# Q/K split pipeline of the projection phase reworked (split straight from PSUM, three store slots, lagged middle and low parts), softmax scale moved into the exponential, and late issue of the phase-three loads

A Trainium2 kernel in raw Bass, reviewed for correctness before it was run.

## The reference

~~~python
import numpy as np
import jax
import jax.numpy as jnp
def _softmax(x, axis=-1):
    return jax.nn.softmax(x, axis=axis)
def _gelu(x):
    return jax.nn.gelu(x, approximate=True)
def _silu(x):
    return jax.nn.silu(x)
def _sigmoid(x):
    return jax.nn.sigmoid(x)
def _layernorm(x, axis=-1, eps=1e-05):
    m = jnp.mean(x, axis=axis, keepdims=True)
    v = jnp.var(x, axis=axis, keepdims=True)
    return (x - m) / jnp.sqrt(v + eps)
def _scatter_add(tgt, idx, src, axis=0):
    return tgt.at[idx].add(src)
def _segment_sum(src, seg, n):
    return jax.ops.segment_sum(src, seg, n)
kernel_name = 'mk_sandwich_d1_jaxref_r8_29403e'
def setup_inputs(seed: int=0):
    np.random.seed(seed)
    _w = jnp.asarray
    def _L0_attn_setup():
        import jax, jax.numpy as jnp
        import numpy as np
        import math
        B, L, D, H = (32, 64, 512, 32)
        HD = D // H
        key = jax.random.key(seed)
        ks = jax.random.split(key, 9)
        s = 1.0 / math.sqrt(D)
        return {'x': jax.random.normal(ks[0], (B, L, D), jnp.float32), 'Wq': jax.random.normal(ks[1], (D, D), jnp.float32) * s, 'bq': jax.random.normal(ks[2], (D,), jnp.float32) * s, 'Wk': jax.random.normal(ks[3], (D, D), jnp.float32) * s, 'bk': jax.random.normal(ks[4], (D,), jnp.float32) * s, 'Wv': jax.random.normal(ks[5], (D, D), jnp.float32) * s, 'bv': jax.random.normal(ks[6], (D,), jnp.float32) * s, 'Wo': jax.random.normal(ks[7], (D, D), jnp.float32) * s, 'bo': jax.random.normal(ks[8], (D,), jnp.float32) * s}
    _L0_attn_in = _L0_attn_setup()
    def _L0_ffn_setup():
        import jax, jax.numpy as jnp
        import numpy as np
        THRESH_FACTOR = 0.7
        def _bitlinear(x, w, scale):
            w_abs = jnp.abs(w)
            thr = jnp.mean(w_abs) * THRESH_FACTOR
            wq = jnp.sign(w) * (w_abs > thr).astype(w.dtype)
            w_scaled = wq * scale
            return jnp.einsum('bsd,od->bso', x, w_scaled)
        key = jax.random.key(seed)
        k1, k2, k3, k4 = jax.random.split(key, 4)
        dim, hidden = (512, 2048)
        x = jax.random.normal(k1, (2, 256, dim), dtype=jnp.float32)
        gate_w = jax.random.normal(k2, (hidden, dim), dtype=jnp.float32) / np.sqrt(dim)
        up_w = jax.random.normal(k3, (hidden, dim), dtype=jnp.float32) / np.sqrt(dim)
        down_w = jax.random.normal(k4, (dim, hidden), dtype=jnp.float32) / np.sqrt(hidden)
        return {'x': x, 'gate_w': gate_w, 'gate_scale': jnp.ones((hidden, 1), jnp.float32), 'up_w': up_w, 'up_scale': jnp.ones((hidden, 1), jnp.float32), 'down_w': down_w, 'down_scale': jnp.ones((dim, 1), jnp.float32)}
    _L0_ffn_in = _L0_ffn_setup()
    _d = {'L0_attn_x': _L0_attn_in['x'], 'L0_attn_Wq': _L0_attn_in['Wq'], 'L0_attn_bq': _L0_attn_in['bq'], 'L0_attn_Wk': _L0_attn_in['Wk'], 'L0_attn_bk': _L0_attn_in['bk'], 'L0_attn_Wv': _L0_attn_in['Wv'], 'L0_attn_bv': _L0_attn_in['bv'], 'L0_attn_Wo': _L0_attn_in['Wo'], 'L0_attn_bo': _L0_attn_in['bo'], 'L0_ffn_gate_w': _L0_ffn_in['gate_w'], 'L0_ffn_gate_scale': _L0_ffn_in['gate_scale'], 'L0_ffn_up_w': _L0_ffn_in['up_w'], 'L0_ffn_up_scale': _L0_ffn_in['up_scale'], 'L0_ffn_down_w': _L0_ffn_in['down_w'], 'L0_ffn_down_scale': _L0_ffn_in['down_scale']}
    _x0 = _d['L0_attn_x']
    _d['L0_attn_x'] = jax.random.normal(jax.random.fold_in(jax.random.key(seed), 1), (2, 512, 512), dtype=_x0.dtype)
    del _x0
    return _d
def reference(L0_attn_x, L0_attn_Wq, L0_attn_bq, L0_attn_Wk, L0_attn_bk, L0_attn_Wv, L0_attn_bv, L0_attn_Wo, L0_attn_bo, L0_ffn_gate_w, L0_ffn_gate_scale, L0_ffn_up_w, L0_ffn_up_scale, L0_ffn_down_w, L0_ffn_down_scale):
    def _L0_attn_ref(x, Wq, bq, Wk, bk, Wv, bv, Wo, bo):
        import jax, jax.numpy as jnp
        import numpy as np
        import math
        B, L, D, H = (32, 64, 512, 32)
        HD = D // H
        b, l, d = x.shape
        h, hd = (H, HD)
        q = (x @ Wq.T + bq).reshape(b, l, h, hd).transpose(0, 2, 1, 3)
        k = (x @ Wk.T + bk).reshape(b, l, h, hd).transpose(0, 2, 1, 3)
        v = (x @ Wv.T + bv).reshape(b, l, h, hd).transpose(0, 2, 1, 3)
        scores = jnp.einsum('bhqd,bhkd->bhqk', q, k) / math.sqrt(hd)
        causal = jnp.tril(jnp.ones((l, l), bool))
        scores = jnp.where(causal, scores, -jnp.inf)
        att = jax.nn.softmax(scores, axis=-1)
        out = jnp.einsum('bhqk,bhkd->bhqd', att, v)
        out = out.transpose(0, 2, 1, 3).reshape(b, l, d)
        return out @ Wo.T + bo
    def _L0_ffn_ref(x, gate_w, gate_scale, up_w, up_scale, down_w, down_scale):
        import jax, jax.numpy as jnp
        import numpy as np
        THRESH_FACTOR = 0.7
        def _bitlinear(x, w, scale):
            w_abs = jnp.abs(w)
            thr = jnp.mean(w_abs) * THRESH_FACTOR
            wq = jnp.sign(w) * (w_abs > thr).astype(w.dtype)
            w_scaled = wq * scale
            return jnp.einsum('bsd,od->bso', x, w_scaled)
        gate = _bitlinear(x, gate_w, gate_scale)
        up = _bitlinear(x, up_w, up_scale)
        hidden = jax.nn.silu(gate) * up
        out = _bitlinear(hidden, down_w, down_scale)
        return out
    x = L0_attn_x
    x = x + _layernorm(_L0_attn_ref(_layernorm(x, axis=-1), L0_attn_Wq, L0_attn_bq, L0_attn_Wk, L0_attn_bk, L0_attn_Wv, L0_attn_bv, L0_attn_Wo, L0_attn_bo), axis=-1)
    x = x + _layernorm(_L0_ffn_ref(_layernorm(x, axis=-1), L0_ffn_gate_w, L0_ffn_gate_scale, L0_ffn_up_w, L0_ffn_up_scale, L0_ffn_down_w, L0_ffn_down_scale), axis=-1)
    return x
_drawn_inputs = setup_inputs
def setup_inputs(seed=0):
    import zlib
    import numpy as np
    out = dict(_drawn_inputs(seed))
    spreads = {'L0_ffn_gate_scale': (1.0, 0.2),
     'L0_ffn_up_scale': (1.0, 0.2),
     'L0_ffn_down_scale': (1.0, 0.2)}
    factors = {}
    for name, (base, spread) in spreads.items():
        noise = np.random.default_rng([zlib.crc32(name.encode()), seed]).standard_normal(out[name].shape)
        drawn = base * np.exp(spread * noise) if base else spread * noise
        out[name] = jnp.asarray(drawn.astype(out[name].dtype))
    for name, factor in factors.items():
        out[name] = (out[name] * factor).astype(out[name].dtype)
    return out
~~~

## The kernel before

This version passed the check below.

Parts that the change does not touch are left out, as marked.

~~~python
from contextlib import ExitStack
import concourse.bass as bass
from concourse import mybir
F32 = mybir.dt.float32
F32R = mybir.dt.float32r
BF16 = mybir.dt.bfloat16
F16 = mybir.dt.float16
I32 = mybir.dt.int32
ALU = mybir.AluOpType
ACT = mybir.ActivationFunctionType
AX = mybir.AxisListType
P = 128
EPS = 1e-5
MASKED = -1e30
RSQRT_MAGIC = float(0x5F3759DF)
THRESH_FACTOR = 0.7
RUNS = ((0, 0, 3), (0, 1, 2), (0, 2, 1))
def wait(eng, sem, value):
    if isinstance(value, int) and value <= 0:
        return
    eng.wait_ge(sem, value)
def sandwich_block(nc, x, wqT, wkT, wvT, woT, bq, bk, bv, bo, gateT, upT, downT, gate_s, up_s, down_s, out):
    TOK, D = x.shape
    B = 2
    L = TOK // B
    H = 32
    HD = D // H
    KT = D // P
    TT = TOK // P
    LT = L // P
    HID = gateT.shape[2]
    HT = HID // P
    GH = 4
    NG = H // GH * B
    ROWS = sum(n for _, _, n in RUNS) * HD
    MROWS = ROWS + 2
    SLOTS = 4
    q_parts = nc.dram_tensor("q_parts", [H, 3 * HD, TOK], BF16, kind="Internal").ap()
    k_parts = nc.dram_tensor("k_parts", [H, 3 * HD, TOK], BF16, kind="Internal").ap()
    ctx = ExitStack()
    with ctx:
        def sb(name, shape, dt, stack=ctx):
            return stack.enter_context(nc.sbuf_tensor(name, shape, dt))
        def ps(name, shape, dt, stack):
            return stack.enter_context(nc.psum_tensor(name, shape, dt))
        def sem(name):
            return ctx.enter_context(nc.semaphore(name))
# ... lines 48 to 51 left out
        v_sb = sb("v_sb", [P, TT, D], F32)
        gate_t = sb("gate_t", [P, KT, HID], F16)
        up_t = sb("up_t", [P, KT, HID], F16)
        down_t16 = sb("down_t16", [P, HT, D], BF16)
        gs_n = sb("gs_n", [P, HT], F32)
        us_n = sb("us_n", [P, HT], F32)
        def rsqrt_steps(eng, link, var, y, tmp):
            w = tmp[:, 0, :]
            a = tmp[:, 1, :]
            link(eng.tensor_scalar(w, var, EPS, None, ALU.add))
            link(eng.tensor_scalar(a.bitcast(I32), w.bitcast(I32), 1, None, ALU.logical_shift_right))
            link(eng.tensor_scalar(y.bitcast(I32), a.bitcast(I32), -1.0, RSQRT_MAGIC, ALU.mult, ALU.add))
            for _ in range(3):
                link(eng.tensor_tensor(a, y, w, ALU.mult))
                link(eng.scalar_tensor_tensor(out=a, in0=a, scalar=-0.5, in1=y, op0=ALU.mult, op1=ALU.mult))
                link(eng.scalar_tensor_tensor(out=y, in0=a, scalar=1.5, in1=y, op0=ALU.add, op1=ALU.mult))
        ph = ExitStack()
        with ph:
            xs = sb("xs", [P, TT, D], F32, ph)
            xnT = sb("xnT", [P, KT, TOK], F32, ph)
            w_sb = [sb(f"w_{n}", [P, KT, D], F32, ph) for n in "qkv"]
            bq_sb = sb("bq_sb", [P, KT], F32, ph)
            bq4 = sb("bq4", [P, KT], F32, ph)
            bk_sb = sb("bk_sb", [P, KT], F32, ph)
            bv_sb = sb("bv_sb", [P, D], F32, ph)
            gs_sb = sb("gs_sb", [P, HT], F32, ph)
            us_sb = sb("us_sb", [P, HT], F32, ph)
            stats = sb("stats", [P, TT, 6], F32, ph)
            mv = sb("mv", [P, TT, 2], F32, ph)
            rstd = sb("rstd", [P, TT], F32, ph)
            rtmp = sb("rtmp", [P, 2, LT], F32, ph)
            full = sb("full", [P, 2, L], F32, ph)
            rest = sb("rest", [P, 2, L], F32, ph)
            parts = sb("parts", [P, 2, 3, L], BF16, ph)
            CH = 4
            CW = KT * HID // CH
            RAW = 7
            raw = sb("raw", [P, RAW, CW], F32, ph)
            above = sb("above", [P, CW], BF16, ph)
            junk = sb("junk", [P, CW], BF16, ph)
            asum = sb("asum", [P, 3 * CH], F32, ph)
            ones = sb("ones", [P, P], F32, ph)
            tot = sb("tot", [P, 3], F32, ph)
            thr = sb("thr", [P, 3], F32, ph)
            nthr = sb("nthr", [P, 3], F32, ph)
            turned = [ps(f"turned{i}", [P, L], F32, ph) for i in range(2)]
            proj = [ps(f"proj{i}", [P, L], F32, ph) for i in range(4)]
            abs_total = ps("abs_total", [P, CH], F32, ph)
            s_x = [sem(f"x_loaded{t}") for t in range(TT)]
            s_w = [sem(f"w_loaded{n}") for n in "qkv"]
            s_small = sem("small_loaded")
            s_raw = [sem(f"raw_loaded{i}") for i in range(RAW)]
            s_ident = sem("ident_made")
            s_ones = sem("ones_made")
            s_mask = sem("mask_made")
            s_link = sem("dve_link")
            s_bq4 = sem("bq4_made")
            s_xn = sem("x_normed")
            s_turn = sem("x_turned")
            s_xnT = sem("xnT_copied")
            s_proj = sem("proj_ready")
            s_full = sem("full_ready")
            s_hi = sem("high_ready")
            s_rest = sem("rest_ready")
            s_mid = sem("mid_ready")
            s_low = sem("low_ready")
            s_vev = sem("v_copied")
            s_parts = [sem(f"parts_stored{i}") for i in range(2)]
            s_asum = sem("abs_summed")
            s_abst = sem("abs_total_ready")
            s_thr = sem("thr_ready")
            s_above = sem("above_ready")
            s_tern = sem("ternary_ready")
            units = []
            for b in range(B):
                units += [("q", c, b) for c in range(KT)] + [("k", c, b) for c in range(KT)]
                units += [("v", b * LT + t, b) for t in range(LT)]
            qk_units = [u for u in units if u[0] != "v"]
            raw_src = [gateT, upT, downT.rearrange("p (a h) d -> p a (h d)", a=CH)]
            abs_after = {4 + int(1.4 * j): j for j in range(3 * CH)}
            block = ph.enter_context(nc.Block())
            @block.sync
            def _(sp):
                def load_x(t):
                    sp.dma_start(xs[:, t, :], x[t * P:(t + 1) * P, :]).then_inc(s_x[t], 16)
                for t in range(LT):
                    load_x(t)
                sp.dma_start(w_sb[0][:, :, :], wqT).then_inc(s_w[0], 16)
                sp.dma_start(bq_sb[:, :], bq).then_inc(s_small, 16)
                sp.dma_start(bk_sb[:, :], bk).then_inc(s_small, 16)
                sp.dma_start(bv_sb[:, :], bv).then_inc(s_small, 16)
                sp.dma_start(gs_sb[:, :], gate_s).then_inc(s_small, 16)
                sp.dma_start(us_sb[:, :], up_s).then_inc(s_small, 16)
                sp.dma_start(w_sb[1][:, :, :], wkT).then_inc(s_w[1], 16)
                for t in range(LT, TT):
                    load_x(t)
                sp.dma_start(w_sb[2][:, :, :], wvT).then_inc(s_w[2], 16)
                def load_raw(j):
                    wait(sp, s_tern, j - RAW + 1)
                    sp.dma_start(raw[:, j % RAW, :], raw_src[j // CH][:, j % CH, :]).then_inc(s_raw[j % RAW], 16)
                for j in range(RAW):
                    load_raw(j)
                later = list(range(RAW, 3 * CH))
                for n, (kind, c, b) in enumerate(qk_units):
                    sp.wait_ge(s_low, n + 1)
                    for part in range(3):
                        row = HD * (part if kind == "q" else 2 - part)
                        dst = (q_parts if kind == "q" else k_parts)[8 * c:8 * c + 8, row:row + HD, b * L:(b + 1) * L]
                        sp.dma_start(dst, parts[:, n % 2, part, :]).then_inc(s_parts[n % 2], 16)
                    if n >= 7 and later:
                        load_raw(later.pop(0))
                for j in later:
                    load_raw(j)
                for i in range(2):
                    sp.wait_ge(s_parts[i], 48 * len(qk_units) // 2)
            @block.gpsimd
            def _(pool):
                pool.memset(identf[:, :], 0.0).then_inc(s_ident, 1)
                pool.wait_ge(s_ident, 1)
                pool.affine_select(out=identf[:, :], in_=identf[:, :], compare_op=ALU.not_equal, fill=1.0,
                                   base=0, pattern=[[-1, P]], channel_multiplier=1).then_inc(s_ident, 1)
                pool.wait_ge(s_ident, 2)
                pool.tensor_copy(ident16[:, :], identf[:, :]).then_inc(s_ident, 1)
                pool.tensor_copy(identb[:, :], identf[:, :]).then_inc(s_ident, 1)
                pool.memset(ones[:, :], 1.0).then_inc(s_ones, 1)
                pool.memset(later_keys[:, :, :], 0.0).then_inc(s_mask, 1)
                pool.wait_ge(s_mask, 1)
# ... lines 179 to 181 left out
            def _(pe):
                pe.wait_ge(s_ident, 2)
                pe.wait_ge(s_ones, 1)
                def turn(t):
                    pe.wait_ge(s_xn, t // LT * LT + t % LT + 1)
                    wait(pe, s_xnT, t - 1)
                    for k in range(KT):
                        mm = pe.transpose(turned[t % 2][:, k * P:(k + 1) * P], xs[:, t, k * P:(k + 1) * P], identf[:, :])
                    mm.then_inc(s_turn, 1)
                def threshold_sum(m):
                    pe.wait_ge(s_asum, CH * (m + 1))
                    wait(pe, s_thr, m)
                    pe.matmul(abs_total[:, :], ones[:, :], asum[:, CH * m:CH * m + CH], start=True, stop=True).then_inc(s_abst, 1)
                sums = {8: 0, 14: 1, 20: 2}
                for t in range(LT):
                    turn(t)
                for n, (kind, c, b) in enumerate(units):
                    if n == 4:
                        for t in range(LT, TT):
                            turn(t)
                    pe.wait_ge(s_w["qkv".index(kind)], 16)
                    pe.wait_ge(s_xnT, LT * (b + 1))
                    before = units[:max(n - 3, 0)]
                    wait(pe, s_full, sum(u[0] != "v" for u in before))
                    wait(pe, s_vev, sum(u[0] == "v" for u in before))
                    for k in range(KT):
                        if kind == "v":
                            mm = pe.matmul(proj[n % 4][:, :], xnT[:, k, c * P:(c + 1) * P], w_sb[2][:, k, :],
                                           start=k == 0, stop=k == KT - 1)
                        else:
                            w = w_sb["qk".index(kind)]
                            mm = pe.matmul(proj[n % 4][:, :], w[:, k, c * P:(c + 1) * P], xnT[:, k, b * L:(b + 1) * L],
                                           start=k == 0, stop=k == KT - 1)
                    mm.then_inc(s_proj, 1)
                    if n in sums:
                        threshold_sum(sums[n])
            @block.scalar
            def _(act):
                def copy_turned(t):
                    act.wait_ge(s_turn, t + 1)
                    act.activation(xnT[:, :, t * P:(t + 1) * P],
                                   turned[t % 2][:, :].rearrange("p (k t) -> p k t", k=KT), ACT.Identity).then_inc(s_xnT, 1)
                def abs_sum(j):
                    act.wait_ge(s_raw[j % RAW], 16 * (j // RAW + 1))
                    if j:
                        act.wait_ge(s_asum, j)
                    act.activation(junk[:, :], raw[:, j % RAW, :], ACT.Abs, accum_out=asum[:, j:j + 1]).then_inc(s_asum, 1)
                for t in range(LT):
                    copy_turned(t)
                q = 0
                for n, (kind, c, b) in enumerate(units):
                    if n == 2:
                        for t in range(LT, TT):
                            copy_turned(t)
                    if n == 0:
                        act.wait_ge(s_small, 80)
                        act.wait_ge(s_bq4, 1)
                    if kind != "v":
                        act.wait_ge(s_proj, n + 1)
                        wait(act, s_low, q - 1)
                        if q >= 2:
                            act.wait_ge(s_parts[q % 2], 48 * (q // 2))
                        if kind == "q":
                            act.activation(full[:, q % 2, :], proj[n % 4][:, :], ACT.Identity, bias=bq4[:, c:c + 1],
                                           scale=float(HD) ** -0.5).then_inc(s_full, 1)
                        else:
                            act.activation(full[:, q % 2, :], proj[n % 4][:, :], ACT.Identity,
                                           bias=bk_sb[:, c:c + 1]).then_inc(s_full, 1)
                        act.wait_ge(s_full, q + 1)
                        act.activation(parts[:, q % 2, 0, :], full[:, q % 2, :], ACT.Copy).then_inc(s_hi, 1)
                        act.wait_ge(s_rest, q + 1)
                        act.activation(parts[:, q % 2, 1, :], rest[:, q % 2, :], ACT.Copy).then_inc(s_mid, 1)
                        q += 1
                    if n in abs_after:
                        abs_sum(abs_after[n])
            @block.vector
            def _(dve):
                chain = [0]
                def link(ins):
                    chain[0] += 1
                    ins.then_inc(s_link, 1)
                    dve.wait_ge(s_link, chain[0])
                def norm(b):
                    for t in range(b * LT, (b + 1) * LT):
                        dve.wait_ge(s_x[t], 16)
                        link(dve.bn_stats(stats[:, t, :], xs[:, t, :]))
                        link(dve.bn_aggr(mv[:, t, :], stats[:, t, :]))
                    rsqrt_steps(dve, link, mv[:, b * LT:(b + 1) * LT, 1], rstd[:, b * LT:(b + 1) * LT], rtmp)
                    for t in range(b * LT, (b + 1) * LT):
                        dve.tensor_scalar(xs[:, t, :], xs[:, t, :], mv[:, t, 0:1], rstd[:, t:t + 1],
                                          ALU.subtract, ALU.mult).then_inc(s_xn, 1)
                def threshold(m):
                    dve.wait_ge(s_abst, m + 1)
                    link(dve.tensor_reduce(tot[:, m:m + 1], abs_total[:, :], AX.X, ALU.add))
                    link(dve.tensor_scalar(thr[:, m:m + 1], tot[:, m:m + 1], 1.0 / (P * KT * HID), THRESH_FACTOR,
                                           ALU.mult, ALU.mult))
                    dve.tensor_scalar(nthr[:, m:m + 1], thr[:, m:m + 1], -1.0, None, ALU.mult).then_inc(s_thr, 1)
                    dve.wait_ge(s_thr, m + 1)
                down_v = down_t16[:, :, :].rearrange("p (a h) d -> p a (h d)", a=CH)
                dests = [gate_t, up_t, down_v]
                def ternary(j):
                    m = j // CH
                    wait(dve, s_tern, j)
                    dve.tensor_scalar(above[:, :], raw[:, j % RAW, :], thr[:, m:m + 1], None, ALU.is_gt).then_inc(s_above, 1)
                    dve.wait_ge(s_above, j + 1)
                    dve.scalar_tensor_tensor(out=dests[m][:, j % CH, :], in0=raw[:, j % RAW, :], scalar=nthr[:, m:m + 1],
                                             in1=above[:, :], op0=ALU.is_lt, op1=ALU.subtract).then_inc(s_tern, 1)
                norm(0)
                dve.wait_ge(s_small, 80)
                dve.tensor_scalar(bq4[:, :], bq_sb[:, :], float(HD) ** -0.5, None, ALU.mult).then_inc(s_bq4, 1)
                dve.tensor_scalar(gs_n[:, :], gs_sb[:, :], -1.0, None, ALU.mult)
                dve.tensor_scalar(us_n[:, :], us_sb[:, :], -1.0, None, ALU.mult)
                norm(1)
                work = {8: [("t", 0)], 9: [0], 10: [1], 11: [2], 12: [3], 14: [("t", 1)], 15: [4], 16: [5], 17: [6],
                        18: [7], 20: [("t", 2)], 21: [8], 22: [9], 23: [10, 11]}
                q = 0
                for n, (kind, c, b) in enumerate(units):
                    if kind == "v":
                        dve.wait_ge(s_proj, n + 1)
                        dve.tensor_tensor(v_sb[:, c, :], proj[n % 4][:, :], bv_sb[:, :], ALU.add).then_inc(s_vev, 1)
                    else:
                        dve.wait_ge(s_hi, q + 1)
                        dve.tensor_tensor(rest[:, q % 2, :], full[:, q % 2, :], parts[:, q % 2, 0, :],
                                          ALU.subtract).then_inc(s_rest, 1)
                        dve.wait_ge(s_mid, q + 1)
                        dve.tensor_tensor(parts[:, q % 2, 2, :], rest[:, q % 2, :], parts[:, q % 2, 1, :],
                                          ALU.subtract).then_inc(s_low, 1)
                        q += 1
                    for w in work.get(n, []):
                        if isinstance(w, tuple):
                            threshold(w[1])
                        else:
                            ternary(w)
        attn = sb("attn", [P, TT, D], F32)
        wo_sb = sb("wo_sb", [P, KT, D], F32)
        bo_sb = sb("bo_sb", [P, D], F32)
        ds_sb = sb("ds_sb", [P, D], F32)
        xr = sb("xr", [P, TT, D], F32)
        c_wo = sem("wo_loaded")
        c_small = sem("small3_loaded")
        c_x = sem("x_reloaded")
        ph = ExitStack()
        with ph:
# ... lines 325 to 329 left out
            probs = [sb(f"probs{k}", [P, GH, L - k * P], F32, ph) for k in range(LT)]
            vals = sb("vals", [P, 2, LT, GH, 2 * HD], F32, ph)
            oT = sb("oT", [P, 2, L], F32, ph)
            rden = sb("rden", [P, 2, LT, GH], F32, ph)
# ... lines 334 to 359 left out
            F = len(fills)
            BANKS = 3
# ... lines 362 to 365 left out
            U = SLOTS
            def steps(eng, step):
                for s in range(U):
                    step(0, s, s)
                with eng.Fori(1, NG // U) as i:
                    for s in range(U):
                        step(i, s, None)
                for s in range(3):
                    step(NG // U, s, NG + s)
            def has(n, lag):
                return n is None or 0 <= n - lag < NG
            block = ph.enter_context(nc.Block())
            @block.sync
            def _(sp):
                def load(i, s):
                    h0 = 8 * i + 4 * (s % 2)
                    t0 = (s // 2) * L
                    sl = a_load[s]
                    row = 0
                    for q0, k0, n in RUNS:
                        for dst, src, first in ((qs, q_parts, q0), (ks, k_parts, k0)):
                            rows = src[bass.ds(h0, GH), first * HD:(first + n) * HD, t0:t0 + L]
                            sp.dma_start(dst[row:row + n * HD, s, :, :], rows.rearrange("h r t -> r h t")).then_inc(sl, 16)
                        row += n * HD
                def step(i, s, n):
                    if has(n, 0):
                        wait(sp, a_s2, F * (U * i + s - 3))
                        load(i, s)
                    if n == U - 1:
                        sp.dma_start(wo_sb[:, :, :], woT).then_inc(c_wo, 16)
                        sp.dma_start(bo_sb[:, :], bo).then_inc(c_small, 16)
                        sp.dma_start(ds_sb[:, :], down_s).then_inc(c_small, 16)
                        sp.dma_start(xr[:, :, :], x.rearrange("(t p) d -> p t d", p=P)).then_inc(c_x, 16)
                    if has(n, 2):
                        m = (s - 2) % U
                        sp.wait_ge(a_nml, U * i + s - 1)
                        for part in range(2):
                            row = qs[ROWS + part:ROWS + part + 1, m, :, :].rearrange("o h (q t) -> o (h q) t", t=P)
                            sp.dma_start(row, nm[:, s % 2, part, :]).then_inc(a_mrow[m], 16)
                steps(sp, step)
            @block.gpsimd
            def _(pool):
                pool.memset(vals[:, :, :, :, :], 1.0).then_inc(a_vones, 1)
                pool.wait_ge(a_vones, 1)
                pool.memset(tick_p[:, :], 0.0).then_inc(a_vones, 1)
                pool.wait_ge(a_vones, 2)
                for s in range(SLOTS):
                    pool.memset(ks[ROWS:P, s, :, :], 1.0).then_inc(a_kones, 1)
                    pool.wait_ge(a_kones, s + 1)
                def gather(i, s):
                    h0 = 8 * i + 4 * (s % 2)
                    t0 = (s // 2) * LT
                    pool.tensor_copy(vals[:, s % 2, :, :, 0:HD],
                                     v_sb[:, t0:t0 + LT, bass.ds(h0 * HD, GH * HD)].rearrange("p t (h d) -> p t h d", h=GH)
                                     ).then_inc(a_vals, 1)
                def step(i, s, n):
                    at = U * i + s
                    for k in range(LT):
                        if has(n, 2):
                            wait(pool, a_exp, F * (at - 2) + done_fills[k])
                            if n is None:
                                pool.tensor_tensor(tick_p[:, LT * s + k + 1:LT * s + k + 2], tick_p[:, 0:1], tick_p[:, 0:1], ALU.add)
                            tri = probs[k][:, :, 0:P]
                            pool.affine_select(out=tri, in_=tri, compare_op=ALU.is_ge, fill=0.0, base=0,
# ... lines 430 to 439 left out
            def _(pe):
# ... lines 441 to 452 left out
                def shifted(i, s, n, u):
# ... lines 454 to 458 left out
                    if u == 0:
                        pe.wait_ge(a_mrow[sl], 32 * (i + 1) if s >= 2 else 32 * i)
                        if n is not None and n < 2 + SLOTS:
                            pe.wait_ge(a_kones, sl + 1)
                    wait(pe, a_exp, bank_free(at, u))
                    for h in range(heads):
                        mm = pe.matmul(bank[:, h, :], ks[0:MROWS, sl, h0 + h, k * P:(k + 1) * P],
# ... lines 466 to 476 left out
                def step(i, s, n):
                    at = U * i + s
                    for u in range(F):
# ... lines 480 to 489 left out
                        if u == 8 and has(n, 3):
                            pe.wait_ge(a_oev, at - 2)
                            if has(n, 1):
                                pe.wait_ge(a_nml, at)
                            else:
                                pe.wait_ge(a_norm, at - 3)
                            for t in range(LT):
                                mm = pe.transpose(misc[:, t * P:(t + 1) * P], oT[:, (s - 3) % 2, t * P:(t + 1) * P], identf[:, :])
                            mm.then_inc(a_oT, 1)
                        if u in (7, 10) and has(n, 2):
                            products(at - 2, (s - 2) % 2, (u - 7) // 3)
                steps(pe, step)
            @block.scalar
            def _(act):
                def step(i, s, n):
                    at = U * i + s
                    for u in range(F):
                        if has(n, 2):
                            r, h0, heads = fills[u]
                            k = LT - r
                            act.wait_ge(a_s2, F * (at - 2) + u + 1)
                            wait(act, a_pv, 4 * (at - 3) + k + 1)
                            act.activation(probs[k][:, h0:h0 + heads, :],
                                           s2[u % BANKS][:, 0:heads * r * P].rearrange("p (h t) -> p h t", h=heads),
                                           ACT.Exp).then_inc(a_exp, 1)
                        if u == 3 and has(n, 3):
                            act.wait_ge(a_pv, 4 * (at - 2))
                            wait(act, a_oT, at - 4)
                            act.activation(oT[:, (s - 3) % 2, :], o_ps[:, :], ACT.Copy).then_inc(a_oev, 1)
                        if u == 4 and has(n, 1):
                            act.wait_ge(a_mT, at)
                            if n is None or n >= 3:
                                sl = (s - 3) % U
                                act.wait_ge(a_mrow[sl], 32 * (i + 1) if s >= 3 else 32 * i)
                            act.activation(nm[:, (s - 1) % 2, 0, :], misc[0:GH * LT, 0:P], ACT.Copy,
                                           scale=-1.0).then_inc(a_nmh, 1)
                steps(act, step)
            @block.vector
            def _(dve):
                def step(i, s, n):
                    at = U * i + s
                    maxima = mx[:, s % 2, :].rearrange("p (h q) -> p h q", h=GH)
                    for u in range(F):
# ... lines 533 to 540 left out
                        if u == 5 and has(n, 1):
                            dve.wait_ge(a_nmh, at)
                            dve.scalar_tensor_tensor(out=nm[:, (s - 1) % 2, 1, :], in0=misc[0:GH * LT, 0:P], scalar=-1.0,
                                                     in1=nm[:, (s - 1) % 2, 0, :], op0=ALU.mult, op1=ALU.subtract).then_inc(a_nml, 1)
                        if u == 9 and has(n, 3):
                            dve.wait_ge(a_oT, at - 2)
                            sums = misc[:, :].rearrange("p (t h e) -> p t h e", t=LT, h=GH)
                            r = rden[:, s % 2, :, :]
                            dve.reciprocal(r, sums[:, :, :, HD]).then_inc(a_den, 1)
                            dve.wait_ge(a_den, at - 2)
                            g, gi = ((s - 3) % U, i if s >= 3 else i - 1)
                            dst = attn[:, (g // 2) * LT:(g // 2 + 1) * LT, bass.ds((8 * gi + 4 * (g % 2)) * HD, GH * HD)]
                            dve.tensor_tensor(dst.rearrange("p t (h d) -> p t h d", h=GH), sums[:, :, :, 0:HD],
                                              r.unsqueeze(3).to_broadcast([P, LT, GH, HD]), ALU.mult).then_inc(a_norm, 1)
                steps(dve, step)
        ph = ExitStack()
        with ph:
            STAGES = TT // 2 + 1
# ... lines 559 to 621 left out
            def _(pe):
# ... lines 623 to 633 left out
                def turn_x2(t):
# ... lines 635 to 642 left out
                    mm.then_inc(c_xT, 1)
                pe.wait_ge(c_wo, 16)
                turn_attn(0)
                turn_attn(1)
# ... lines 647 to 687 left out
            def _(act):
                def copy_attnT(t):
                    act.wait_ge(c_aT, t + 1)
                    wait(act, c_y, t - 1)
                    act.activation(attnT[:, t % 2, :, :], g_ps[t % 2][:, :].rearrange("p (k t) -> p k t", k=KT),
                                   ACT.Copy).then_inc(c_aTc, 1)
                def copy_x2T(t):
                    act.wait_ge(c_xT, t + 1)
                    act.activation(x2T[:, :, :, t * P:(t + 1) * P], turned_bank(t), ACT.Copy).then_inc(c_x2T, 1)
                def norms(p):
                    act.wait_ge(c_r, p + 1)
                    for i, t in enumerate(range(2 * p, min(2 * p + 2, TT))):
                        act.activation(y1[:, t % LT, :], y1[:, t % LT, :], ACT.Identity, bias=nmr[:, p, i:i + 1],
                                       scale=rstd[:, p, i:i + 1]).then_inc(c_n1, 1)
                    for i, t in enumerate(range(max(2 * p - 2, 0), 2 * p)):
                        wait(act, c_lo, t - 1)
                        act.activation(x2[:, t % 2, :], xr[:, t, :], ACT.Identity, bias=nmr[:, p, 2 + i:3 + i],
                                       scale=rstd[:, p, 2 + i:3 + i]).then_inc(c_n2, 1)
                        act.wait_ge(c_n2, t + 1)
                        wait(act, c_xT, t - 3)
                        act.activation(xh[:, t % 4, 0, :], x2[:, t % 2, :], ACT.Copy).then_inc(c_hi, 1)
                for t in range(LT):
                    copy_attnT(t)
# ... lines 711 to 718 left out
                def step(b, n, ht, a, k):
# ... lines 720 to 722 left out
                    if ht is not None:
                        act.wait_ge(f_g, n + 1)
                        wait(act, f_h, n - 1)
                        act.activation(silu[:, a, :], g_ps[a][:, :], ACT.Silu, scale=gs_n[:, bass.ds(ht, 1)]).then_inc(f_silu, 1)
                        act.wait_ge(f_h, n + 1)
                        wait(act, f_d, n - 1 - b)
                        if b and k in (0, 1):
                            act.wait_ge(f_y, LT * b)
                        act.activation(hidH[:, a, :], hid[:, a, :], ACT.Copy).then_inc(f_hh, 1)
                    if b and k == 1:
                        norm(0)
                def norm(b):
                    act.wait_ge(f_r, b + 1)
                    for t in range(LT):
                        act.activation(y1[:, t, :], y1[:, t, :], ACT.Identity, bias=nmrF[:, b * LT + t:b * LT + t + 1],
                                       scale=rstdF[:, b * LT + t:b * LT + t + 1]).then_inc(f_n, 1)
                hidden_steps(act, step)
                norm(1)
            @block.vector
            def _(dve):
# ... lines 743 to 752 left out
                def rstd_of(var, mean, r, m, tmp, done):
                    rsqrt_steps(dve, link, var, r, tmp)
                    dve.scalar_tensor_tensor(out=m, in0=mean, scalar=-1.0, in1=r, op0=ALU.mult, op1=ALU.mult).then_inc(done, 1)
                def norms(p):
                    new = range(2 * p, min(2 * p + 2, TT))
                    old = range(max(2 * p - 2, 0), 2 * p)
                    for t in old:
                        dve.wait_ge(c_n1, t + 1)
                        dve.tensor_tensor(xr[:, t, :], xr[:, t, :], y1[:, t % LT, :], ALU.add).then_inc(c_x1, 1)
                    for i, t in enumerate(old):
                        dve.wait_ge(c_x1, t + 1)
                        mark(dve.bn_stats(stats[:, p, 2 + i, :], xr[:, t, :]))
                    for i, t in enumerate(new):
                        dve.wait_ge(c_y, t + 1)
                        wait(dve, c_x1, t - LT + 1)
                        dve.tensor_tensor(y1[:, t % LT, :], y_ps[t % LT][:, :], bo_sb[:, :], ALU.add).then_inc(c_y1, 1)
                        dve.wait_ge(c_y1, t + 1)
                        mark(dve.bn_stats(stats[:, p, i, :], y1[:, t % LT, :]))
# ... lines 771 to 775 left out
                    rstd_of(mv[:, p, slots, 1], mv[:, p, slots, 0], rstd[:, p, slots], nmr[:, p, slots],
                            rtmp[:, :, slots], c_r)
                dve.wait_ge(c_small, 32)
                link(dve.tensor_scalar(ds_n[:, :], ds_sb[:, :], -1.0, None, ALU.mult))
                dve.wait_ge(c_x, 16)
                for p in range(STAGES):
                    norms(p)
                def finish(b):
                    ts = slice(b * LT, (b + 1) * LT)
                    for t in range(LT):
                        dve.wait_ge(f_y, b * LT + t + 1)
                        wait(dve, f_o, (b - 1) * LT + t + 1)
                        dve.tensor_tensor(y1[:, t, :], y_ps[t][:, :], ds_n[:, :], ALU.mult).then_inc(f_ys, 1)
                        dve.wait_ge(f_ys, b * LT + t + 1)
                        mark(dve.bn_stats(statsF[:, b * LT + t, :], y1[:, t, :]))
# ... lines 791 to 794 left out
                    rstd_of(mvF[:, ts, 1], mvF[:, ts, 0], rstdF[:, ts], nmrF[:, ts], rtmp, f_r)
                def add(b):
                    for t in range(LT):
                        dve.wait_ge(f_n, b * LT + t + 1)
                        dve.tensor_tensor(xr[:, b * LT + t, :], xr[:, b * LT + t, :], y1[:, t, :], ALU.add).then_inc(f_o, 1)
                def step(b, n, ht, a, k):
                    if ht is not None:
# ... lines 802 to 804 left out
                        dve.scalar_tensor_tensor(out=hid[:, a, :], in0=u_ps[a][:, :], scalar=us_n[:, bass.ds(ht, 1)],
                                                 in1=silu[:, a, :], op0=ALU.mult, op1=ALU.mult).then_inc(f_h, 1)
                        dve.wait_ge(f_hh, n + 1)
                        dve.tensor_tensor(hidL[:, a, :], hid[:, a, :], hidH[:, a, :].bitcast(F32), ALU.subtract).then_inc(f_hl, 1)
                    if k == HT:
                        finish(b)
# ... lines 811 to 815 left out
            def _(pool):
# ... lines 817 to 821 left out
                for t in range(TT):
                    pool.wait_ge(c_hi, t + 1)
                    wait(pool, c_xT, t - 3)
                    pool.tensor_tensor(xh[:, t % 4, 1, :], x2[:, t % 2, :], xh[:, t % 4, 0, :], ALU.subtract).then_inc(c_lo, 1)
                    upto = 2 + (HT - 2) * (t + 1) // TT
                    for h in range(widened, upto):
                        widen(h)
                    widened = upto
            @block.sync
            def _(sp):
                for t in range(TT):
                    sp.wait_ge(f_o, t + 1)
                    sp.dma_start(out[t * P:(t + 1) * P, :], xr[:, t, :]).then_inc(f_st, 16)
                sp.wait_ge(f_st, 16 * TT)
def kernel(L0_attn_x, L0_attn_Wq, L0_attn_bq, L0_attn_Wk, L0_attn_bk, L0_attn_Wv, L0_attn_bv, L0_attn_Wo, L0_attn_bo,
           L0_ffn_gate_w, L0_ffn_gate_scale, L0_ffn_up_w, L0_ffn_up_scale, L0_ffn_down_w, L0_ffn_down_scale):
# ... lines 838 to 840 left out
    D = L0_attn_x.shape[-1]
# ... lines 842 to 856 left out
    args = [nc.dram_tensor(f"in_{n}", a.shape, mybir.dt.from_np(a.dtype), kind="ExternalInput").ap() for n, a in arrays.items()]
    out = nc.dram_tensor("out_0", arrays["x"].shape, F32, kind="ExternalOutput").ap()
# ... lines 859 to 862 left out
~~~

## The change

The change drops the fp32 staging tile `full`: the Scalar engine writes the bf16 high part straight from the projection bank, and the Vector engine forms the remainder from the same bank and the bias. The middle and low parts run one unit behind the high part and remainder, with three `parts` slots, so that the two engines stop waiting on each other within a unit. The 1/sqrt(HD) factor leaves the Q projection and becomes the `scale` of the `Exp` activation, which removes `bq4`. The loads of `wo_sb`, `bo_sb`, `ds_sb` and `xr` move to the tail of the attention phase, away from its opening loads.

~~~diff
--- before.py
+++ after.py
@@ -70,20 +70,19 @@
             xs = sb("xs", [P, TT, D], F32, ph)
             xnT = sb("xnT", [P, KT, TOK], F32, ph)
             w_sb = [sb(f"w_{n}", [P, KT, D], F32, ph) for n in "qkv"]
             bq_sb = sb("bq_sb", [P, KT], F32, ph)
-            bq4 = sb("bq4", [P, KT], F32, ph)
             bk_sb = sb("bk_sb", [P, KT], F32, ph)
             bv_sb = sb("bv_sb", [P, D], F32, ph)
             gs_sb = sb("gs_sb", [P, HT], F32, ph)
             us_sb = sb("us_sb", [P, HT], F32, ph)
             stats = sb("stats", [P, TT, 6], F32, ph)
             mv = sb("mv", [P, TT, 2], F32, ph)
             rstd = sb("rstd", [P, TT], F32, ph)
             rtmp = sb("rtmp", [P, 2, LT], F32, ph)
-            full = sb("full", [P, 2, L], F32, ph)
             rest = sb("rest", [P, 2, L], F32, ph)
-            parts = sb("parts", [P, 2, 3, L], BF16, ph)
+            PB = 3
+            parts = sb("parts", [P, PB, 3, L], BF16, ph)
             CH = 4
             CW = KT * HID // CH
             RAW = 7
             raw = sb("raw", [P, RAW, CW], F32, ph)
@@ -104,20 +103,18 @@
             s_ident = sem("ident_made")
             s_ones = sem("ones_made")
             s_mask = sem("mask_made")
             s_link = sem("dve_link")
-            s_bq4 = sem("bq4_made")
             s_xn = sem("x_normed")
             s_turn = sem("x_turned")
             s_xnT = sem("xnT_copied")
             s_proj = sem("proj_ready")
-            s_full = sem("full_ready")
             s_hi = sem("high_ready")
             s_rest = sem("rest_ready")
             s_mid = sem("mid_ready")
             s_low = sem("low_ready")
             s_vev = sem("v_copied")
-            s_parts = [sem(f"parts_stored{i}") for i in range(2)]
+            s_parts = [sem(f"parts_stored{i}") for i in range(PB)]
             s_asum = sem("abs_summed")
             s_abst = sem("abs_total_ready")
             s_thr = sem("thr_ready")
             s_above = sem("above_ready")
@@ -156,15 +153,15 @@
                     sp.wait_ge(s_low, n + 1)
                     for part in range(3):
                         row = HD * (part if kind == "q" else 2 - part)
                         dst = (q_parts if kind == "q" else k_parts)[8 * c:8 * c + 8, row:row + HD, b * L:(b + 1) * L]
-                        sp.dma_start(dst, parts[:, n % 2, part, :]).then_inc(s_parts[n % 2], 16)
+                        sp.dma_start(dst, parts[:, n % PB, part, :]).then_inc(s_parts[n % PB], 16)
                     if n >= 7 and later:
                         load_raw(later.pop(0))
                 for j in later:
                     load_raw(j)
-                for i in range(2):
-                    sp.wait_ge(s_parts[i], 48 * len(qk_units) // 2)
+                for i in range(PB):
+                    sp.wait_ge(s_parts[i], 48 * len(qk_units[i::PB]))
             @block.gpsimd
             def _(pool):
                 pool.memset(identf[:, :], 0.0).then_inc(s_ident, 1)
                 pool.wait_ge(s_ident, 1)
@@ -201,9 +198,9 @@
                             turn(t)
                     pe.wait_ge(s_w["qkv".index(kind)], 16)
                     pe.wait_ge(s_xnT, LT * (b + 1))
                     before = units[:max(n - 3, 0)]
-                    wait(pe, s_full, sum(u[0] != "v" for u in before))
+                    wait(pe, s_rest, sum(u[0] != "v" for u in before))
                     wait(pe, s_vev, sum(u[0] == "v" for u in before))
                     for k in range(KT):
                         if kind == "v":
                             mm = pe.matmul(proj[n % 4][:, :], xnT[:, k, c * P:(c + 1) * P], w_sb[2][:, k, :],
@@ -227,32 +224,30 @@
                         act.wait_ge(s_asum, j)
                     act.activation(junk[:, :], raw[:, j % RAW, :], ACT.Abs, accum_out=asum[:, j:j + 1]).then_inc(s_asum, 1)
                 for t in range(LT):
                     copy_turned(t)
+                def high_part(n, q, kind, c):
+                    act.wait_ge(s_proj, n + 1)
+                    wait(act, s_parts[q % PB], 48 * (q // PB))
+                    bias = bq_sb if kind == "q" else bk_sb
+                    act.activation(parts[:, q % PB, 0, :], proj[n % 4][:, :], ACT.Identity,
+                                   bias=bias[:, c:c + 1]).then_inc(s_hi, 1)
+                def mid_part(q):
+                    act.wait_ge(s_rest, q + 1)
+                    act.activation(parts[:, q % PB, 1, :], rest[:, q % 2, :], ACT.Copy).then_inc(s_mid, 1)
+                act.wait_ge(s_small, 80)
                 q = 0
                 for n, (kind, c, b) in enumerate(units):
                     if n == 2:
                         for t in range(LT, TT):
                             copy_turned(t)
-                    if n == 0:
-                        act.wait_ge(s_small, 80)
-                        act.wait_ge(s_bq4, 1)
                     if kind != "v":
-                        act.wait_ge(s_proj, n + 1)
-                        wait(act, s_low, q - 1)
-                        if q >= 2:
-                            act.wait_ge(s_parts[q % 2], 48 * (q // 2))
-                        if kind == "q":
-                            act.activation(full[:, q % 2, :], proj[n % 4][:, :], ACT.Identity, bias=bq4[:, c:c + 1],
-                                           scale=float(HD) ** -0.5).then_inc(s_full, 1)
-                        else:
-                            act.activation(full[:, q % 2, :], proj[n % 4][:, :], ACT.Identity,
-                                           bias=bk_sb[:, c:c + 1]).then_inc(s_full, 1)
-                        act.wait_ge(s_full, q + 1)
-                        act.activation(parts[:, q % 2, 0, :], full[:, q % 2, :], ACT.Copy).then_inc(s_hi, 1)
-                        act.wait_ge(s_rest, q + 1)
-                        act.activation(parts[:, q % 2, 1, :], rest[:, q % 2, :], ACT.Copy).then_inc(s_mid, 1)
+                        high_part(n, q, kind, c)
+                        if q:
+                            mid_part(q - 1)
                         q += 1
+                    if q == len(qk_units) and kind == "v" and c == LT:
+                        mid_part(q - 1)
                     if n in abs_after:
                         abs_sum(abs_after[n])
             @block.vector
             def _(dve):
@@ -287,26 +282,34 @@
                     dve.scalar_tensor_tensor(out=dests[m][:, j % CH, :], in0=raw[:, j % RAW, :], scalar=nthr[:, m:m + 1],
                                              in1=above[:, :], op0=ALU.is_lt, op1=ALU.subtract).then_inc(s_tern, 1)
                 norm(0)
                 dve.wait_ge(s_small, 80)
-                dve.tensor_scalar(bq4[:, :], bq_sb[:, :], float(HD) ** -0.5, None, ALU.mult).then_inc(s_bq4, 1)
                 dve.tensor_scalar(gs_n[:, :], gs_sb[:, :], -1.0, None, ALU.mult)
                 dve.tensor_scalar(us_n[:, :], us_sb[:, :], -1.0, None, ALU.mult)
                 norm(1)
                 work = {8: [("t", 0)], 9: [0], 10: [1], 11: [2], 12: [3], 14: [("t", 1)], 15: [4], 16: [5], 17: [6],
                         18: [7], 20: [("t", 2)], 21: [8], 22: [9], 23: [10, 11]}
+                def rest_part(n, q, kind, c):
+                    dve.wait_ge(s_hi, q + 1)
+                    wait(dve, s_low, q - 1)
+                    bias = bq_sb if kind == "q" else bk_sb
+                    dve.scalar_tensor_tensor(out=rest[:, q % 2, :], in0=proj[n % 4][:, :], scalar=bias[:, c:c + 1],
+                                             in1=parts[:, q % PB, 0, :], op0=ALU.add, op1=ALU.subtract).then_inc(s_rest, 1)
+                def low_part(q):
+                    dve.wait_ge(s_mid, q + 1)
+                    dve.tensor_tensor(parts[:, q % PB, 2, :], rest[:, q % 2, :], parts[:, q % PB, 1, :],
+                                      ALU.subtract).then_inc(s_low, 1)
                 q = 0
                 for n, (kind, c, b) in enumerate(units):
                     if kind == "v":
+                        if q == len(qk_units) and c == LT:
+                            low_part(q - 1)
                         dve.wait_ge(s_proj, n + 1)
                         dve.tensor_tensor(v_sb[:, c, :], proj[n % 4][:, :], bv_sb[:, :], ALU.add).then_inc(s_vev, 1)
                     else:
-                        dve.wait_ge(s_hi, q + 1)
-                        dve.tensor_tensor(rest[:, q % 2, :], full[:, q % 2, :], parts[:, q % 2, 0, :],
-                                          ALU.subtract).then_inc(s_rest, 1)
-                        dve.wait_ge(s_mid, q + 1)
-                        dve.tensor_tensor(parts[:, q % 2, 2, :], rest[:, q % 2, :], parts[:, q % 2, 1, :],
-                                          ALU.subtract).then_inc(s_low, 1)
+                        rest_part(n, q, kind, c)
+                        if q:
+                            low_part(q - 1)
                         q += 1
                     for w in work.get(n, []):
                         if isinstance(w, tuple):
                             threshold(w[1])
@@ -390,19 +393,19 @@
                 def step(i, s, n):
                     if has(n, 0):
                         wait(sp, a_s2, F * (U * i + s - 3))
                         load(i, s)
-                    if n == U - 1:
-                        sp.dma_start(wo_sb[:, :, :], woT).then_inc(c_wo, 16)
-                        sp.dma_start(bo_sb[:, :], bo).then_inc(c_small, 16)
-                        sp.dma_start(ds_sb[:, :], down_s).then_inc(c_small, 16)
-                        sp.dma_start(xr[:, :, :], x.rearrange("(t p) d -> p t d", p=P)).then_inc(c_x, 16)
                     if has(n, 2):
                         m = (s - 2) % U
                         sp.wait_ge(a_nml, U * i + s - 1)
                         for part in range(2):
                             row = qs[ROWS + part:ROWS + part + 1, m, :, :].rearrange("o h (q t) -> o (h q) t", t=P)
                             sp.dma_start(row, nm[:, s % 2, part, :]).then_inc(a_mrow[m], 16)
+                    if n == NG + 1:
+                        sp.dma_start(wo_sb[:, :, :], woT).then_inc(c_wo, 16)
+                        sp.dma_start(bo_sb[:, :], bo).then_inc(c_small, 16)
+                        sp.dma_start(ds_sb[:, :], down_s).then_inc(c_small, 16)
+                        sp.dma_start(xr[:, :, :], x.rearrange("(t p) d -> p t d", p=P)).then_inc(c_x, 16)
                 steps(sp, step)
             @block.gpsimd
             def _(pool):
                 pool.memset(vals[:, :, :, :, :], 1.0).then_inc(a_vones, 1)
@@ -510,9 +513,9 @@
                             act.wait_ge(a_s2, F * (at - 2) + u + 1)
                             wait(act, a_pv, 4 * (at - 3) + k + 1)
                             act.activation(probs[k][:, h0:h0 + heads, :],
                                            s2[u % BANKS][:, 0:heads * r * P].rearrange("p (h t) -> p h t", h=heads),
-                                           ACT.Exp).then_inc(a_exp, 1)
+                                           ACT.Exp, scale=float(HD) ** -0.5).then_inc(a_exp, 1)
                         if u == 3 and has(n, 3):
                             act.wait_ge(a_pv, 4 * (at - 2))
                             wait(act, a_oT, at - 4)
                             act.activation(oT[:, (s - 3) % 2, :], o_ps[:, :], ACT.Copy).then_inc(a_oev, 1)
~~~

## The check

The check is the build for the chip, then a run in the instruction-level simulator with its race detector on. The run must end, and the outputs must be finite and agree with the reference within bounds. The ways it can end:

A. it passes
B. a data race: two accesses to the same memory (SBUF, PSUM or DRAM) that nothing orders, a PSUM bank conflict among them
C. a semaphore race: a wait that different increments can meet, or an increment or clear that is not ordered with a wait and can change what the wait sees
D. deadlock or hang: instructions wait on each other for ever, whether the build finds the cycle, the simulator stops, or the run times out
E. NaN or inf turns up in an output or on the way
F. wrong values: finite, but they differ from the reference by more than the check allows
G. a read of memory that was never written or still holds another tile's data, or an access out of bounds
H. the build refuses the kernel: no space, an operand or instruction that the hardware rules do not allow, or a check of the builder such as low-precision accumulation
I. the chip stops the program with an error

## The review, before the run

Sizes: TOK 1024, L 512, HD 16, KT = LT = 4. There are 24 units: q at n 0–3, k at 4–7, v at 8–11, then q at 12–15, k at 16–19, v at 20–23. That makes 16 q/k units.

**Projection banks.** `proj[n % 4]` now has two readers, `high_part` on ACT and `rest_part` on DVE. PE reuses the bank after `wait(pe, s_rest, ...)`, counted over `units[:n-3]`, which includes n-4. `rest_part` waits `s_hi >= q + 1`, so `s_rest` covers both reads. The same wait keeps ACT and DVE from reading one bank together. Each `proj` tile is exactly one 2 KiB bank, so neighbouring units use different banks.

**`rest`, two slots.** `rest_part(q)` overwrites what `mid_part(q-2)` and `low_part(q-2)` read. It waits `s_low >= q-1`, which is `low_part(q-2)` complete, and that one had waited for `s_mid >= q-1`. `low_part(q-1)` reads DVE's own earlier `rest` through the `s_rest` → `s_mid` chain, so the same-engine read is ordered too.

**`parts`, three slots.** `high_part(q)` waits `s_parts[q % PB] >= 48 * (q // PB)`. Exactly q//3 earlier units used that slot, each with three DMAs of 16. SP cannot issue the next unit of that slot until `s_low` passes it, which needs this `high_part`, so no later increment can help meet the wait. The middle and low writes follow through `s_hi` and `s_mid`. The closing waits are 288, 240 and 240, for 6, 5 and 5 units.

**Lag and flush.** `mid_part(7)` and `low_part(7)` run at n=12. `mid_part(15)` and `low_part(15)` run at n=20, the only place where q is 16 and c equals LT. So `s_low` reaches 16 and SP's loop ends.

**Deadlock, the place that deserves the least trust.** SP's iteration 7 now waits for `s_low >= 8`, which arrives at DVE's n=12, and only then issues `load_raw(7)`.
- The first user of raw 7 is `abs_sum(7)` at ACT's n=13. `s_tern >= 1` has come from DVE's n=9.
- `threshold(1)` at DVE's n=14 needs `s_asum >= 8`, hence that `abs_sum(7)`, and nothing in it depends on DVE past n=12.
- Raw 8, 9, 10 and 11 are issued after low 8, 9, 10 and 11 (DVE n=13, 14, 15, 16). They need `s_tern` 2 to 5 (n=10, 11, 12, 15) and are read at ACT n=15, 16, 18, 19.
- `high_part(15)` at n=19 needs unit 12 stored. That needs `low_part(12)` at DVE's n=17, and SP first passing `load_raw(11)` at `s_tern >= 5`.
- `threshold(2)` at n=20 needs `abs_sum(11)` at ACT's n=19, which is before `mid_part(15)`.
- At the start, ACT's n=1 waits for `rest_part(0)`, which follows `norm(1)`. That depends only on the x loads and the small loads. The turns at PE's n=4 meet the copies at ACT's n=2.

No cycle was found.

**Bias reads.** ACT and DVE both wait `s_small >= 80` (five loads of 16) before touching `bq_sb` or `bk_sb`.

**Numerics.** 0.25 is a power of two, so the unscaled split holds the same mantissas as before. The maxima and both `nm` rows come from the same unscaled scores, so `Exp` with `scale=float(HD) ** -0.5` receives the same argument. The causal zeroing is done after the exponential, and -1e30 stays finite and dominant. The remainder `(proj + bias) - high` is formed in fp32, so dropping `full` loses nothing.

**Moved loads.** `n == NG + 1` is 17 and occurs once, in the tail `step(NG // U, 1, 17)`; inside the Fori n is None. The targets are allocated outside the phase's stack. The visible consumers are ordered by `pe.wait_ge(c_wo, 16)`, `dve.wait_ge(c_small, 32)` and `dve.wait_ge(c_x, 16)`. ACT's reads of `xr` follow `c_r`, which is behind the `c_x` wait.

**Operands and space.** `scalar_tensor_tensor` takes one PSUM input, one bf16 SBUF input and a `[P, 1]` fp32 scalar, a form the `nm` code already uses with a constant scalar. The PSUM skill page allows one PSUM tensor input per Vector instruction. SBUF shrinks: `full` frees 4096 bytes per partition and the third slot takes 3072. No visible line still names `full`, `bq4` or `s_full`; the omitted lines are unchanged.

Chances: A 93%, B 2%, C 1%, D 2%, E 0.3%, F 0.7%, G 0.3%, H 0.6%, I 0.1%.

Forecast: A.

## The result

The version passed the check.

## Which parts matter

Each of these was run through the same check:

- the change without its part at lines 394 to 514 (from `if n == U - 1:`) of the kernel before: produced NaN or inf ("NonfiniteError: dt.float32@s2_0_set:[[512, 128], [1, 512]]_acted has 1 nonfinite elements, 0.00152587890625%")

## Why

The version passed, so the orderings below are supported by that run. Apart from the left-out part described next, each slip named is reasoned from the code and not run.

**The scale in `Exp`.** The Q split now carries unscaled values, so `scale=float(HD) ** -0.5` must supply the factor 0.25 after the maximum has been subtracted. The run without the part at lines 394 to 514 removed this scale, and also put the phase-three loads back at `n == U - 1`. It ended with one non-finite element in the activation of an `s2_0` bank. 0.00152587890625% is 1 of 128 × 512.

The likely mechanism is a masked key. `pool.affine_select(out=tri, ...)` zeroes later keys only after `Exp` has run, so a later key can reach `Exp` above its row's causal maximum. Fp32 `exp` overflows near 88.7. Such an argument times 0.25 is only about 22, which is finite and is then replaced by zero. Had nothing overflowed, the softmax would still have been four times too sharp. 0.25 is a power of two, so moving it past the bf16 split costs no precision.

**The projection bank.** ACT reads it in `high_part` and DVE reads it again in `rest_part`. `dve.wait_ge(s_hi, q + 1)` puts DVE second, and `wait(pe, s_rest, ...)` makes PE wait for that second read. Making PE wait on `s_hi` instead would have let it refill the bank under DVE's read.

**The remainder.** `rest_part` subtracts the stored `parts[:, q % PB, 0, :]`, so whatever rounding ACT applied to the high part is carried into the remainder.

**Two `rest` slots.** `rest_part(q)` waits `s_low >= q - 1`, which is `low_part(q-2)` complete. That one had waited for `mid_part(q-2)`. Both readers of the slot are finished.

**Three `parts` slots.** `wait(act, s_parts[q % PB], 48 * (q // PB))` counts exactly the earlier users of the slot. Keeping `q // 2` would have hung at q = 2. `high_part(2)` comes before unit 2's stores in the chain, yet it would have waited for 48 on `s_parts[2]`, which those stores are the first to raise.

**The lag and the raw loads.** `mid_part(15)` and `low_part(15)` are flushed at n = 20. Without the flush, SP's wait for `s_low >= 16` would never be met. Unit 7's low part moves to DVE's n = 12, so `load_raw(7)` is issued after that. Its first reader `abs_sum(7)` is at ACT's n = 13, and `threshold(1)` is at DVE's n = 14. No wait turns back on itself.

**The moved loads.** `n == NG + 1` is reached once, in the unrolled tail. The visible consumers wait on `c_wo`, `c_small` and `c_x`, or, as ACT does for `xr`, on DVE work that follows such a wait.

**What is not settled.** The left-out run removed two things together; the tensor it names points to the scale, but neither was tried alone. Why a score gap would pass 88.7 is not shown either. Independent draws would give unscaled scores a spread of about 4. `L0_attn_x` and `Wq` are drawn from keys derived from one seed, and whether they coincide was not examined. The omitted lines that form the maxima are also unseen.

## On a chip

The pass leaves open the values of `Exp` on silicon: the ScalarE skill page reports an error of up to 165 ULP measured on trn2, and nothing shown compares that with the simulator. That ACT and DVE never meet on a projection bank rests on the code's `s_proj`, `s_hi`, `s_rest` and `s_vev` waits. No run on a chip is shown, and no speed gain was measured.

## The review in hindsight

The forecast was right. The deciding steps were the trip-by-trip count of the lagged pipeline, notably `load_raw(7)` against `abs_sum(7)` and `threshold(1)`, and the sentence that `Exp` "receives the same argument". Since the version before had passed with that same argument, this closed the question of overflow.

One step was left short. The review wrote "The causal zeroing is done after the exponential, and -1e30 stays finite and dominant", but did not draw the consequence that later keys can enter `Exp` with positive arguments. The scale can therefore be needed for finite values and not only for the right temperature. The `affine_select` on `probs` with `fill=0.0`, placed behind `a_exp`, shows that the zeroing comes after `Exp`, and the run without the part agrees with the rest. The conclusion was unaffected.

## What to carry to other kernels

When a scale is moved across a softmax, check the range of every element that reaches the exponential, including those masked to zero only afterwards; here the run without the scale, which also had the loads moved back, produced a non-finite value. When an intermediate buffer is removed and its consumers read PSUM directly, move the producer's reuse wait to the last reader and keep the two readers ordered, since two engines on one bank and quadrant at the same time collide according to the PSUM skill page. When a pipeline gains a lag or a slot, recount every wait per slot, and check that the last unit is flushed.
